# Transformer decoder layer: attention, quantised cross product, low-rank expert feed-forward

A Trainium2 kernel in raw Bass, and a series of changes to it. Each change is traced through the code, then its result is given.

The kernel writes one instruction stream per engine and orders the streams with counting semaphores. Most weights arrive by DMA in the four slots of `raw`; the scalar engine copies each into a high part such as `w_hi`, the vector or pool engine subtracts to get a low part such as `w_lo`, and the tensor engine forms each weight product from high and low parts. Key and query heads are projected four per loop trip, their squares are summed for the RMS norms, and attention then runs over head pairs while value and output weights stream through the same slots. A quantised product with `ctx_q` follows, and then a feed-forward part in which a base product and a routed low-rank expert product accumulate in the same PSUM tensor `p_flat[t]`. The vector engine adds the residual `x_res`, and the sync engine stores the four token tiles.

## The inputs

The reference program's inputs, by name, type and shape:

~~~text
x: float32 [2, 256, 512]
ctx_4096: float32 [2, 512, 512]
L0_attn_Wq: float32 [512, 4096]
L0_attn_bq: float32 [4096]
L0_attn_Wk: float32 [512, 4096]
L0_attn_bk: float32 [4096]
L0_attn_Wv: float32 [512, 4096]
L0_attn_bv: float32 [4096]
L0_attn_Wo: float32 [4096, 512]
L0_attn_bo: float32 [512]
L0_attn_gq: float32 [4096]
L0_attn_gk: float32 [4096]
L0_xattn_x1_scale: float32 [1]
L0_xattn_x1_zp: float32 [1]
L0_xattn_x2_scale: float32 [1]
L0_xattn_x2_zp: float32 [1]
L0_ffn_base_W: float32 [512, 512]
L0_ffn_base_b: float32 [512]
L0_ffn_router_W: float32 [15, 512]
L0_ffn_router_b: float32 [15]
L0_ffn_A: float32 [8, 16, 512]
L0_ffn_B: float32 [8, 512, 16]
L0_ffn_expert_map: int32 [15]
~~~

## The kernel

This version passes the check below. Parts that the changes do not touch are left out, as marked.

~~~python
from contextlib import ExitStack
import concourse.bass as bass
from concourse import mybir
F32 = mybir.dt.float32
F32R = mybir.dt.float32r
BF16 = mybir.dt.bfloat16
I32 = mybir.dt.int32
ALU = mybir.AluOpType
ACT = mybir.ActivationFunctionType
AX = mybir.AxisListType
P = 128
B, S, D = 2, 256, 512
T = B * S
NT = T // P
NC = D // P
SKV = 512
NH, DH = 32, 128
NP = NH // 2
NS = 2 * NH
PW = 2 * DH
INNER = NH * DH
NE, RK, NR = 8, 16, 15
RA = P + NR + 1
EPS_LN, EPS_RMS = 1e-5, 1e-6
ROUND = 12582912.0
WARM_UP = 10
MID = 128.0
QMIN, QMAX = 0.0, 255.0
U1 = 2 * NH
def decoder_layer(nc, x, ctx_t, wk, wq, wv, wo, bk, bq, bv, bo, gk, gq, qscal, ra_w, base_b, router_b, bm_w,
                  expert_map, out):
    st = ExitStack()
    with st:
        def sem(name):
            return st.enter_context(nc.semaphore(name))
        def bank(name, shape, dt=F32):
            return st.enter_context(nc.psum_tensor(name, shape, dt))
        base = (nc.sbuf_base + 63) // 64 * 64
        top = [base]
        def place(name, shape, dt, at=None):
            size = {F32: 4, F32R: 4, BF16: 2, I32: 4}[dt]
            for n in shape[1:]:
                size *= n
            if at is None:
                at = top[0]
                top[0] += (size + 31) // 32 * 32
            return nc.alloc_sbuf_tensor_at(name, shape, dt, offset=at), at
        def here(name, shape, dt, at=None):
            return place(name, shape, dt, at)[0]
        xnt_hi = here("xnt_hi", [P, NC, T], F32R)
# ... lines 51 to 100 left out
        KS = T * 4
# ... lines 102 to 107 left out
        ctx_kept = nc.dram_tensor("ctx_kept", (P, B * NC, SKV), BF16, kind="Internal").ap()
# ... lines 109 to 228 left out
        x2_done = sem("x2_done")
        x3_normed = sem("x3_normed")
        base_b_added = sem("base_b_added")
        rab_hi_done = sem("rab_hi_done")
        rab_lo_done = sem("rab_lo_done")
        x3t_ready = sem("x3t_ready")
        x3_hi_done = sem("x3_hi_done")
        x3_lo_done = sem("x3_lo_done")
        low_rank_ready = sem("low_rank_ready")
        max_taken = sem("max_taken")
        router_exp_done = sem("router_exp_done")
        experts_marked = sem("experts_marked")
        hw_done = sem("hw_done")
        hwt_ready = sem("hwt_ready")
        hwt_hi_done = sem("hwt_hi_done")
        hwt_lo_done = sem("hwt_lo_done")
        y_ready = sem("y_ready")
        out_done = sem("out_done")
        def peeled(n, first, end):
            return isinstance(n, int) and first <= n < end
        def head(a, h):
            return a[:, bass.ds(h, 1), :].rearrange("p a t -> p (a t)")
        def column(a, h):
            return a[:, bass.ds(h, 1)]
        def parts(n):
            return [w[:, n, 0:NC * DH].rearrange("p (c n) -> p c n", c=NC) for w in (w_hi, w_lo)]
        def pair_parts(n):
            return [w[:, n, :].rearrange("p (c n) -> p c n", c=NC) for w in (w_hi, w_lo)]
        block = st.enter_context(nc.Block())
        @block.sync
        def _(sp):
            for t in range(NT):
                sp.dma_start(xin[:, t, :], x[t]).then_inc(x_landed[t], 16)
            for r in range(4):
                sp.dma_start(raw[:, r, :], wk[r]).then_inc(w_landed[r], 16)
            for dst, src in ((bk_c, bk), (bq_c, bq), (bv_c, bv), (g_c, gk), (gq_c, gq)):
                sp.dma_start(dst[:], src).then_inc(const_landed, 16)
            def load_heads(w, i, before):
                for r in range(4):
                    sp.wait_ge(w_lo_dve, before + 4 * i + r - 3)
                    sp.dma_start(raw[:, r, :], w[bass.ds(4 * i + r, 1)].rearrange("a p n -> (a p) n")
                                 ).then_inc(w_landed[r], 16)
# ... lines 271 to 284 left out
            def load_wv(pair, c, n):
                sp.dma_start(raw[:, n, :], wv[bass.ds(2 * pair + c, 1)].rearrange("a p n -> (a p) n")
                             ).then_inc(w_landed[n], 16)
            def load_wo(h):
                sp.dma_start(raw[:, 1, :], wo[bass.ds(h, 1)].rearrange("a p n -> (a p) n")
                             ).then_inc(w_landed[1], 16)
            for n in range(4):
                sp.wait_ge(w_lo_dve, U1 - 3 + n if n < 2 else U1 + n - 1)
                load_wv(n // 2, n % 2, n % 2)
            def pair_loads(p):
                for j in range(3 if peeled(p, NP - 1, NP) else 4):
                    if peeled(p, 0, 1) and j < 2:
                        sp.wait_ge(w_lo_dve, U1 + 3 + j)
                    else:
                        sp.wait_ge(w_lo_pool, 4 * p + j - 1)
                    if j % 2:
                        load_wo(2 * p + j // 2)
                    else:
                        load_wv(p + 2, j // 2, 0)
            pair_loads(0)
            with sp.Fori(1, 8) as p:
                pair_loads(p)
            pair_loads(8)
            pair_loads(9)
            sp.wait_ge(scores_ready, 2 * 18)
            pair_loads(10)
            sp.dma_start(ra_f[:], ra_w).then_inc(ra_landed, 16)
            sp.dma_start(bm_f[:], bm_w).then_inc(bm_landed, 16)
            sp.dma_start(bb_b[:], base_b.partition_broadcast(P)).then_inc(base_b_landed, 16)
            sp.dma_start(rb_b[:], router_b.partition_broadcast(P)).then_inc(router_b_landed, 16)
            sp.dma_start(em_i[:], expert_map.partition_broadcast(P)).then_inc(map_landed, 16)
            pair_loads(11)
            sp.wait_ge(scores_ready, 2 * 22)
            sp.wait_ge(ctx_kept_out, 16)
            sp.dma_start(ctx_q[:], ctx_kept).then_inc(ctx_back, 16)
            for p in range(12, NP - 1):
                pair_loads(p)
            sp.dma_start(wo_last_f[:], wo[NH - 1]).then_inc(wo_last_landed, 16)
            pair_loads(NP - 1)
            for t in range(NT):
                sp.wait_ge(out_done, t + 1)
                sp.dma_start(out[t], xn[:, t, :]).then_inc(stored, 16)
            sp.wait_ge(stored, 16 * NT)
        def column_sums(pe, b):
            if b == 0:
                pe.wait_ge(ctx_back, 16)
                pe.wait_ge(ones_b_made, 1)
            for c in range(NC):
                mm = pe.matmul(p_flat[1 + b], ones_b[:], ctx_q[:, b * NC + c, :], start=(c == 0), stop=(c == NC - 1))
            mm.then_inc(col_sums_ready, 1)
        def add_column_part(pe, t):
            pe.wait_ge(linear_done, t + 1)
            pe.matmul(acc[t][:], ident[:], corr[:, t // 2, :], start=False, stop=True, skip_group_check=True)
        def transpose_q1(pe, t):
            pe.wait_ge(q1_done, t + 1)
            if t >= 2:
                pe.wait_ge(scaled_done, t - 1)
            for c in range(NC):
                mm = pe.transpose(p_flat[2 + t % 2].bitcast(BF16)[:, c * P:(c + 1) * P],
                                  q1[:, t, c * P:(c + 1) * P], ident_b[:])
            mm.then_inc(q1t_ready, 1)
        def quant_product(pe, t):
            pe.wait_ge(q1t_out, t + 1)
            for c in range(NC):
                pe.matmul(p_flat[t % 2], q1t[:, t, c, :], ctx_q[:, t // 2 * NC + c, :], start=(c == 0),
                          stop=(c == NC - 1))
            for c in range(NC):
                mm = pe.matmul(p_flat[2 + t % 2][:, 511:512], q1t[:, t, c, :], ones_b[:, 0:1],
                               start=(c == 0), stop=(c == NC - 1))
            mm.then_inc(product_ready, 1)
        def transpose_x3(pe, t):
            pe.wait_ge(x3_normed, t + 1)
            for c in range(NC):
                mm = pe.transpose(acc[t][:, c * P:(c + 1) * P], xn[:, t, c * P:(c + 1) * P], ident[:])
            mm.then_inc(x3t_ready, 1)
        def low_rank(pe, t):
            pe.wait_ge(x3_lo_done, t + 1)
            if t == 0:
                pe.wait_ge(rab_lo_done, 1)
            hi = ra_hi[:].rearrange("p (c n) -> p c n", c=NC)
            lo = ra_lo[:].rearrange("p (c n) -> p c n", c=NC)
            tt = slice(t * P, (t + 1) * P)
            dst = acc[t][:, 0:RA]
            for c in range(NC):
                pe.matmul(dst, xnt_hi[:, c, tt], hi[:, c, :], start=(c == 0), stop=False)
                pe.matmul(dst, xnt_hi[:, c, tt], lo[:, c, :], start=False, stop=False)
                mm = pe.matmul(dst, xnt_lo[:, c, tt], hi[:, c, :], start=False, stop=(c == NC - 1))
            mm.then_inc(low_rank_ready, 1)
        def base_out(pe, t):
            tt = slice(t * P, (t + 1) * P)
            if t == 0:
                pe.wait_ge(w_lo_pool, NS - 1)
                pe.wait_ge(scaled_done, NT)
            dst = p_flat[t].rearrange("p (g n) -> p g n", g=2)
            for c in range(NC):
                hi, lo = [w[:, :, c * PW:(c + 1) * PW] for w in (w_hi, w_lo)]
                pe.matmul(dst, xnt_hi[:, c, tt], hi, start=(c == 0), stop=False, skip_group_check=True)
                pe.matmul(dst, xnt_hi[:, c, tt], lo, start=False, stop=False, skip_group_check=True)
                pe.matmul(dst, xnt_lo[:, c, tt], hi, start=False, stop=False, skip_group_check=True)
        @block.tensor
        def _(pe):
            pe.wait_ge(consts_made, 1)
            for n in range(WARM_UP):
                pe.matmul(p_flat[0][:, 0:P], ident[:], ones[:], start=True, stop=True)
            for t in range(NT):
                pe.wait_ge(ln_done, t + 1)
                for c in range(NC):
                    mm = pe.transpose(acc[t][:, c * P:(c + 1) * P], xin[:, t, c * P:(c + 1) * P], ident[:])
                mm.then_inc(xt_ready, 1)
            def project(i, r, before):
                u = before + 4 * i + r
                n = r % 2
                pe.wait_ge(w_lo_dve, u + 1)
                if not peeled(u, 0, 2):
                    pe.wait_ge(squared, u - 1)
                hi, lo = parts(n)
                for c in range(NC):
                    pe.matmul(p_flat[2 + n], hi[:, c, :], xnt_hi[:, c, :], start=(c == 0), stop=False)
                    pe.matmul(p_flat[2 + n], lo[:, c, :], xnt_hi[:, c, :], start=False, stop=False)
                    if not peeled(u, 0, 1):
                        mm = pe.matmul(p_flat[2 + n], hi[:, c, :], xnt_lo[:, c, :], start=False,
                                       stop=(c == NC - 1))
                if peeled(u, 0, 1):
                    pe.wait_ge(xt_lo, NT)
                    for c in range(NC):
                        mm = pe.matmul(p_flat[2 + n], hi[:, c, :], xnt_lo[:, c, :], start=False,
                                       stop=(c == NC - 1))
                mm.then_inc(proj_ready, 1)
            def sum_squares(sums, dst, n):
                pe.wait_ge(summed, n)
                for t in range(NT):
                    mm = pe.matmul(dst[:, t:t + 1], sums[:, t * P:(t + 1) * P], ones[:, 0:1],
                                   start=True, stop=True)
                mm.then_inc(ssq_ready, 1)
            pe.wait_ge(xt_hi, NT)
            for r in range(4):
                project(0, r, 0)
            with pe.Fori(1, NH // 4 - 1) as i:
                for r in range(4):
                    project(i, r, 0)
            for r in range(4):
                pe.wait_ge(xb_lo_done, r + 1)
                for part in (xb_hi, xb_lo):
                    mm = pe.matmul(acc[r][:], ident_r[:], part[:, r, :], start=(part is xb_hi), stop=False,
                                   skip_group_check=True)
                mm.then_inc(xb_added, 1)
                project(NH // 4 - 1, r, 0)
            project(0, 0, NH)
            project(0, 1, NH)
            sum_squares(acc_k, p_flat[0], NH)
            project(0, 2, NH)
            project(0, 3, NH)
            pe.wait_ge(diag_made, NT)
            pe.matmul(p_flat[1], ones[:], diag[:].rearrange("p t n -> p (t n)"), start=True, stop=True
                      ).then_inc(rkb_ready, 1)
            with pe.Fori(1, NH // 4) as i:
                for r in range(4):
                    project(i, r, NH)
            def scores(h, b):
                s = 2 * h + b
                if b == 0:
                    pe.wait_ge(kq_lo, 2 * h + 2)
                if not peeled(s, 0, 1):
                    pe.wait_ge(exp_done, 2 * s)
                kb = slice(b * S, (b + 1) * S)
                for a in range(2):
                    qa = slice(b * S + a * P, b * S + (a + 1) * P)
                    pe.matmul(p_s[:, a, :], q_hi[:, qa], k_hi[:, kb], start=True, stop=False)
                    pe.matmul(p_s[:, a, :], q_lo[:, qa], k_hi[:, kb], start=False, stop=False)
                    mm = pe.matmul(p_s[:, a, :], q_hi[:, qa], k_lo[:, kb], start=False, stop=True)
                mm.then_inc(scores_ready, 1)
            def transpose_probs(s, b):
                pe.wait_ge(p_normed, s + 1)
                for m in range(2):
                    for a in range(2):
                        mm = pe.transpose(p_t[:, m, a * P:(a + 1) * P],
                                          probs[:, b, a, m * P:(m + 1) * P], ident[:])
                mm.then_inc(pt_ready, 1)
# ... lines 463 to 561 left out
            base_out(pe, 0)
            transpose_x3(pe, 2)
            low_rank(pe, 1)
            transpose_x3(pe, 3)
            low_rank(pe, 2)
            low_rank(pe, 3)
            base_out(pe, 1)
            base_out(pe, 2)
            pe.wait_ge(hw_done, 1)
            for t in range(NT):
                mm = pe.transpose(acc[0][:, t * P:(t + 1) * P], hw[:, t, :], ident[:])
            mm.then_inc(hwt_ready, 1)
            base_out(pe, 3)
            pe.wait_ge(rab_lo_done, 2)
            pe.wait_ge(hwt_lo_done, 1)
            for t in range(NT):
                y = p_flat[t]
                pe.matmul(y, hwt_hi[:, t, :], bm_hi[:], start=False, stop=False, skip_group_check=True)
                pe.matmul(y, hwt_lo[:, t, :], bm_hi[:], start=False, stop=False, skip_group_check=True)
                pe.matmul(y, hwt_hi[:, t, :], bm_lo[:], start=False, stop=True, skip_group_check=True
                          ).then_inc(y_ready, 1)
        @block.scalar
        def _(act):
            def weights_hi(i, r, before, landed):
                u = before + 4 * i + r
                act.wait_ge(w_landed[r], 16 * (landed + i + 1))
                if not peeled(u, 0, 2):
                    act.wait_ge(proj_ready, u - 1)
                act.copy(w_hi[:, r % 2, 0:NC * DH], raw[:, r, :]).then_inc(w_hi_done, 1)
            def take(i, r, before, dst, bias):
                u = before + 4 * i + r
                act.wait_ge(proj_ready, u + 1)
                if not peeled(u, 0, 2):
                    act.wait_ge(summed, u - 1)
                h = 4 * i + r
                if peeled(u, U1 - 1, U1):
                    act.activation(square[:, r % 2, :], p_flat[2 + r % 2], ACT.Square, bias=column(bias, h)
                                   ).then_inc(squared, 1)
                    act.activation(head(dst, h), p_flat[2 + r % 2], ACT.Identity, bias=column(bias, h))
                else:
                    act.activation(head(dst, h), p_flat[2 + r % 2], ACT.Identity, bias=column(bias, h))
                    act.activation(square[:, r % 2, :], p_flat[2 + r % 2], ACT.Square, bias=column(bias, h)
                                   ).then_inc(squared, 1)
# ... lines 605 to 633 left out
            def pair_weights_hi(n, buf, half_, landed):
                act.wait_ge(w_landed[n], 16 * (NH // 2 + landed))
                act.copy(w_hi[:, buf, half_ * 512:(half_ + 1) * 512], raw[:, n, :]).then_inc(w_hi_done, 1)
            def split_k_hi(h):
                act.copy(k_hi[:], head(k_all, h)).then_inc(kq_hi, 1)
            def split_q_hi(h):
                act.copy(q_hi[:], head(q_all, h)).then_inc(kq_hi, 1)
            def v_half_hi(pair, e, par):
                act.wait_ge(v_ready, 2 * pair + e + 1)
                act.copy(v_hi[:, par, 2 * e:2 * e + 2, :], p_v[:]).then_inc(v_hi_done, 1)
            def exps(h, b):
                s = 2 * h + b
                act.wait_ge(nb_done, s + 1)
                for a in range(2):
                    act.activation(probs[:, b, a, :], p_s[:, a, :], ACT.Exp, bias=nbias[:, b, a:a + 1],
                                   scale=rq_t[:, 2 * b + a:2 * b + a + 1], accum_out=rsum[:, b, a:a + 1]
                                   ).then_inc(exp_done, 1)
# ... lines 651 to 664 left out
            def column_part(b):
                act.wait_ge(col_sums_ready, b + 1)
                act.activation(corr[:, b, :], p_flat[1 + b], ACT.Identity, scale=qc[:, 3:4], bias=qc[:, 6:7]
                               ).then_inc(col_part_done, 1)
            def last_out_hi(b):
                act.wait_ge(pv_done, NS - 1 + b)
                cols = slice(b * S, (b + 1) * S)
                act.activation(o_last_hi[:, cols], (p_o[:] if b == 0 else p_flat[0])[:, cols], ACT.Identity,
                               bias=bv_c[:, NH - 1:NH]).then_inc(o_hi_done, 1)
# ... lines 674 to 718 left out
            act.wait_ge(bm_landed, 16)
            act.copy(bm_hi[:], bm_f[:]).then_inc(rab_hi_done, 1)
            last_out_hi(1)
            column_part(0)
            column_part(1)
            def linear(t):
                act.wait_ge(coef_ready, t // 2 + 1)
                act.activation(xn[:, t, :], acc[t][:], ACT.Identity, scale=cs[:, t:t + 1], bias=cb[:, t:t + 1]
                               ).then_inc(linear_done, 1)
            def q1_out(t):
                act.wait_ge(q1t_ready, t + 1)
                act.copy(q1t[:, t, :, :].rearrange("p c n -> p (c n)"), p_flat[2 + t % 2].bitcast(BF16)[:, 0:D]
                         ).then_inc(q1t_out, 1)
            def scaled(t):
                act.wait_ge(product_ready, t + 1)
                act.activation(rsd[:, t:t + 1], p_flat[2 + t % 2][:, 511:512], ACT.Copy, scale=qc[:, 5:6]
                               ).then_inc(row_part_done, 1)
                act.wait_ge(row_part_done, t + 1)
                act.activation(xn[:, t, :], p_flat[t % 2], ACT.Identity, scale=qc[:, 2:3], bias=rsd[:, t:t + 1]
                               ).then_inc(scaled_done, 1)
            def normalise(t):
                act.wait_ge(coef_ready, 3 + t)
                act.activation(xn[:, t, :], x_res[:, t, :], ACT.Identity, scale=rstd[:, t:t + 1],
                               bias=cb[:, t:t + 1]).then_inc(x3_normed, 1)
            def x3_hi(t):
                act.wait_ge(x3t_ready, t + 1)
                act.copy(xnt_hi[:, :, t * P:(t + 1) * P], acc[t][:].rearrange("p (c n) -> p c n", c=NC)
                         ).then_inc(x3_hi_done, 1)
# ... lines 747 to 768 left out
            act.wait_ge(hwt_ready, 1)
            act.copy(hwt_hi[:].rearrange("p t n -> p (t n)"), acc[0][:]).then_inc(hwt_hi_done, 1)
        @block.gpsimd
        def _(pool):
# ... lines 773 to 787 left out
            def add_square(i, r, before, sums):
                u = before + 4 * i + r
                pool.wait_ge(squared, u + 1)
                if not peeled(u, 0, 1):
                    pool.wait_ge(summed, u)
                pool.tensor_tensor(sums[:], sums[:], square[:, r % 2, :], ALU.add).then_inc(summed, 1)
            for r in range(4):
                add_square(0, r, 0, acc_k)
# ... lines 796 to 800 left out
            for r in range(4):
                add_square(0, r, NH, acc_q)
            with pool.Fori(1, NH // 4) as i:
                for r in range(4):
                    add_square(i, r, NH, acc_q)
            def chunk_lo(dst, hi, slot, n):
                pool.wait_ge(w_hi_done, U1 + n + 1)
                pool.tensor_tensor(dst, raw[:, slot, :], hi, ALU.subtract).then_inc(w_lo_pool, 1)
            def pair_chunk_lo(buf, half_, slot, n):
                cols = slice(half_ * 512, (half_ + 1) * 512)
                chunk_lo(w_lo[:, buf, cols], w_hi[:, buf, cols], slot, n)
            def split_kq_lo(h):
                pool.wait_ge(kq_hi, 2 * h + 1)
                pool.tensor_tensor(k_lo[:], head(k_all, h), k_hi[:], ALU.subtract).then_inc(kq_lo, 1)
                pool.wait_ge(kq_hi, 2 * h + 2)
                pool.tensor_tensor(q_lo[:], head(q_all, h), q_hi[:], ALU.subtract).then_inc(kq_lo, 1)
            pool.wait_ge(ssq_out, 2)
            pool.tensor_tensor(rq_t[:], ssq[:], mhalf[:], ALU.pow).then_inc(rms_done, 1)
            def mark_experts():
                pool.wait_ge(map_landed, 16)
                pool.tensor_copy(emf[:], em_i[:]).then_inc(made, 1)
                pool.wait_ge(made, 6)
                for e in range(NE):
                    ins = pool.tensor_scalar(onehot[:, e, :], emf[:], float(e), None, ALU.is_equal)
                ins.then_inc(experts_marked, 1)
            def split_low_rank():
                pool.wait_ge(rab_hi_done, 1)
                pool.tensor_tensor(ra_lo[:], ra_f[:], ra_hi[:], ALU.subtract).then_inc(rab_lo_done, 1)
                pool.wait_ge(rab_hi_done, 2)
                pool.tensor_tensor(bm_lo[:], bm_f[:], bm_hi[:], ALU.subtract).then_inc(rab_lo_done, 1)
            def pair(p, par, last=False):
                for j in range(4):
                    h = 2 * p + j // 2
                    if j % 2 == 0 and not (last and j == 2):
                        split_kq_lo(h + 1)
                    if last and j == 3:
                        split_low_rank()
                        break
                    if last and j == 2:
                        pool.wait_ge(wo_last_hi_done, 1)
                        pool.tensor_tensor(wo_last_lo[:], wo_last_f[:], wo_last_hi[:], ALU.subtract
                                           ).then_inc(wo_last_done, 1)
                    if j % 2:
                        chunk_lo(wo_lo[:], wo_hi[:], 1, 4 + 4 * p + j)
                    else:
                        pair_chunk_lo(par, j // 2, 0, 4 + 4 * p + j)
                    if peeled(p, NP - 5, NP - 4) and j == 0:
                        pool.memset(ones_b[:], 1.0).then_inc(ones_b_made, 1)
            pair(0, 0)
            with pool.Fori(0, (NP - 6) // 2) as i:
                pair(2 * i + 1, 1)
                pair(2 * i + 2, 0)
            for p in range(NP - 5, NP - 1):
                pair(p, p % 2)
            pair(NP - 1, 1, last=True)
            for g in range(2):
                pool.wait_ge(var_ready, g + 1)
                pool.tensor_tensor(rstd[:, 2 * g:2 * g + 2], vare[:, 2 * g:2 * g + 2], mhalf[:, 0:2], ALU.pow
                                   ).then_inc(rstd_ready, 1)
            mark_experts()
            for t in range(NT):
                pool.wait_ge(var_ready, 3 + t)
                pool.tensor_tensor(rstd[:, t:t + 1], vare[:, t:t + 1], mhalf[:, 0:1], ALU.pow).then_inc(rstd_ready, 1)
            pool.wait_ge(base_b_landed, 16)
            pool.wait_ge(x3_normed, NT)
            for t in range(NT):
                pool.tensor_tensor(x_res[:, t, :], x_res[:, t, :], bb_b[:], ALU.add).then_inc(base_b_added, 1)
        @block.vector
        def _(dve):
            links = 0
            def link(ins):
                nonlocal links
                links += 1
                ins.then_inc(chain, 1)
                dve.wait_ge(chain, links)
            def later(ins):
                nonlocal links
                links += 1
                ins.then_inc(chain, 1)
                return links
            def done(n):
                dve.wait_ge(chain, n)
            def x_stats(t):
                dve.wait_ge(x_landed[t], 16)
                return later(dve.bn_stats(stats[:, t, :], xin[:, t, :]))
            def aggregate(t, n):
                done(n)
                return later(dve.bn_aggr(mv[:, t, :], stats[:, t, :]))
            def x_variance(t, n):
                done(n)
                dve.tensor_scalar(vare[:, t:t + 1], mv[:, t, 1:2], EPS_LN, None, ALU.add).then_inc(ln_var, 1)
            def normalise_x(t):
                dve.wait_ge(ln_rstd, t + 1)
                dve.tensor_scalar(xin[:, t, :], xin[:, t, :], mv[:, t, 0:1], rstd[:, t:t + 1],
                                  ALU.subtract, ALU.mult).then_inc(ln_done, 1)
            st0 = x_stats(0)
            st1 = x_stats(1)
# ... lines 898 to 910 left out
            normalise_x(3)
            def weights_lo(i, r, before):
                dve.wait_ge(w_hi_done, before + 4 * i + r + 1)
                n = r % 2
                dve.tensor_tensor(w_lo[:, n, 0:NC * DH], raw[:, r, :], w_hi[:, n, 0:NC * DH], ALU.subtract
                                  ).then_inc(w_lo_dve, 1)
            def norm_k(i, r):
                h = 4 * i + r
                dve.scalar_tensor_tensor(out=head(k_all, h), in0=head(k_all, h), scalar=column(g_c, h),
                                         in1=rkb[:], op0=ALU.mult, op1=ALU.mult).then_inc(k_normed, 1)
            weights_lo(0, 0, 0)
            for t in range(NT):
                dve.wait_ge(xt_hi, t + 1)
                tt = slice(t * P, (t + 1) * P)
                dve.tensor_tensor(xnt_lo[:, :, tt], acc[t][:].rearrange("p (c n) -> p c n", c=NC),
                                  xnt_hi[:, :, tt], ALU.subtract).then_inc(xt_lo, 1)
            for r in range(1, 4):
                weights_lo(0, r, 0)
# ... lines 929 to 931 left out
            def quant_constants():
                dve.wait_ge(qs_landed, 16)
                dve.reciprocal(qc[:, 0:1], qs_b[:, 0:1])
                dve.reciprocal(qc[:, 1:2], qs_b[:, 2:3])
                dve.tensor_tensor(qc[:, 2:3], qs_b[:, 0:1], qs_b[:, 2:3], ALU.mult)
                dve.tensor_scalar(qc[:, 3:4], qs_b[:, 1:2], -1.0, MID, ALU.mult, ALU.add)
                link(dve.tensor_scalar(qc[:, 4:5], qs_b[:, 3:4], -1.0, MID, ALU.mult, ALU.add))
                link(dve.tensor_tensor(qc[:, 3:4], qc[:, 3:4], qc[:, 2:3], ALU.mult))
                dve.tensor_tensor(qc[:, 5:6], qc[:, 4:5], qc[:, 2:3], ALU.mult)
                link(dve.scalar_tensor_tensor(out=qc[:, 6:7], in0=qc[:, 4:5], scalar=float(D), in1=qc[:, 3:4],
                                              op0=ALU.mult, op1=ALU.mult))
            def quantise_ctx(g, step):
                n = slice(2 * g, 2 * g + 2)
                c = ctx_f[:, n, :]
                if step == 0:
                    dve.wait_ge(ctx_landed[g], 16)
                    dve.tensor_scalar(c, c, qc[:, 1:2], qs_b[:, 3:4], ALU.mult, ALU.add).then_inc(ctx_step, 1)
                elif step == 1:
                    dve.wait_ge(ctx_step, 2 * g + 1)
# ... lines 951 to 955 left out
            def split_x(t, step):
                if step == 0:
                    dve.wait_ge(x_bo_landed, 16 * (NT + 1))
                    dve.tensor_tensor(xb[:, t, :], xb[:, t, :], bo_b[:], ALU.add).then_inc(xb_step, 1)
                elif step == 1:
                    dve.wait_ge(xb_step, 2 * t + 1)
                    dve.tensor_copy(xb_hi[:, t, :], xb[:, t, :]).then_inc(xb_step, 1)
                else:
                    dve.wait_ge(xb_step, 2 * t + 2)
                    dve.tensor_tensor(xb_lo[:, t, :], xb[:, t, :], xb_hi[:, t, :], ALU.subtract
                                      ).then_inc(xb_lo_done, 1)
            for i in range(1, NH // 4):
                for r in range(4):
                    weights_lo(i, r, 0)
                    n = 4 * (i - 1) + r - 3
                    if n < 0:
                        if r == 2:
                            quant_constants()
                    elif n < 12:
                        quantise_ctx(n // 3, n % 3)
                    elif n < 24:
                        split_x(n // 3 - 4, n % 3)
            def mean_squares(src, n):
                dve.wait_ge(ssq_ready, n)
                dve.tensor_scalar(ssq[:], src[:, 0:NT], 1.0 / INNER, EPS_RMS, ALU.mult, ALU.add
                                  ).then_inc(ssq_out, 1)
            for r in range(3):
                weights_lo(0, r, NH)
            mean_squares(p_flat[0], 1)
            weights_lo(0, 3, NH)
            dve.wait_ge(rms_done, 1)
            for t in range(NT):
                dve.tensor_scalar(diag[:, t, :], ident[:], rk_t[:, t:t + 1], None, ALU.mult).then_inc(diag_made, 1)
            weights_lo(1, 0, NH)
            dve.wait_ge(rkb_ready, 1)
            link(dve.tensor_copy(rkb[:], p_flat[1]))
            normed = 0
            for u in range(5, NH):
                weights_lo(u // 4, u % 4, NH)
                for _ in range(2 if u % 5 == 3 else 1):
                    norm_k(normed // 4, normed % 4)
                    normed += 1
            assert normed == NH
            def slot_max(h, b):
                s = 2 * h + b
                dve.wait_ge(scores_ready, s + 1)
                dve.tensor_reduce(nmax[:, b, :], p_s[:], AX.X, ALU.max, negate=True).then_inc(max_done, 1)
                dve.wait_ge(max_done, s + 1)
                dve.tensor_tensor(nbias[:, b, :], nmax[:, b, :], rq_t[:, 2 * b:2 * b + 2], ALU.mult
                                  ).then_inc(nb_done, 1)
            def slot_norm(h, b):
                s = 2 * h + b
                dve.wait_ge(exp_done, 2 * s + 2)
                dve.reciprocal(rinv[:, b, :], rsum[:, b, :]).then_inc(rinv_done, 1)
                dve.wait_ge(rinv_done, s + 1)
                dve.tensor_scalar(probs[:, b, 0, :], probs[:, b, 0, :], rinv[:, b, 0:1], None, ALU.mult)
                dve.tensor_scalar(probs[:, b, 1, :], probs[:, b, 1, :], rinv[:, b, 1:2], None, ALU.mult
                                  ).then_inc(p_normed, 1)
            def v_half_lo(pair, e, par):
                dve.wait_ge(v_hi_done, 2 * pair + e + 1)
                dve.tensor_tensor(v_lo[:, par, 2 * e:2 * e + 2, :], p_v[:], v_hi[:, par, 2 * e:2 * e + 2, :],
                                  ALU.subtract).then_inc(v_lo_done, 1)
            def out_lo(h):
                dve.wait_ge(o_hi_done, h + 1)
                dve.scalar_tensor_tensor(out=o_lo[:], in0=p_o[:], scalar=column(bv_c, h), in1=o_hi[:],
                                         op0=ALU.add, op1=ALU.subtract).then_inc(o_lo_done, 1)
            def first_pairs_lo(n):
                dve.wait_ge(w_hi_done, U1 + n + 1)
                cols = slice(n % 2 * 512, n % 2 * 512 + 512)
                dve.tensor_tensor(w_lo[:, n // 2, cols], raw[:, n % 2, :], w_hi[:, n // 2, cols], ALU.subtract
                                  ).then_inc(w_lo_dve, 1)
# ... lines 1027 to 1039 left out
            def last_out_lo(b):
                dve.wait_ge(o_hi_done, NH + b)
                cols = slice(b * S, (b + 1) * S)
                dve.scalar_tensor_tensor(out=o_last_lo[:, cols], in0=(p_o[:] if b == 0 else p_flat[0])[:, cols],
                                         scalar=bv_c[:, NH - 1:NH], in1=o_last_hi[:, cols], op0=ALU.add,
                                         op1=ALU.subtract).then_inc(o_lo_done, 1)
# ... lines 1046 to 1070 left out
            def pair_stats(g):
                for t in (2 * g, 2 * g + 1):
                    dve.wait_ge(x1_ready, t + 1)
                    n = later(dve.bn_stats(stats[:, t, :], acc[t][:]))
                return n
            def pair_variance(g, n):
                t0 = 2 * g
                done(n)
                later(dve.bn_aggr(mv[:, t0, :], stats[:, t0, :]))
                done(later(dve.bn_aggr(mv[:, t0 + 1, :], stats[:, t0 + 1, :])))
                dve.tensor_scalar(vare[:, t0:t0 + 2], mv[:, t0:t0 + 2, 1], EPS_LN, None, ALU.add
                                  ).then_inc(var_ready, 1)
            def pair_coefficients(g):
                a = slice(2 * g, 2 * g + 2)
                dve.wait_ge(rstd_ready, g + 1)
                link(dve.tensor_scalar(cs[:, a], rstd[:, a], qc[:, 0:1], None, ALU.mult))
                link(dve.tensor_tensor(cm[:, a], mv[:, a, 0], cs[:, a], ALU.mult))
                dve.tensor_scalar(cb[:, a], cm[:, a], -1.0, qs_b[:, 1:2], ALU.mult, ALU.add).then_inc(coef_ready, 1)
            def quantise(t0):
                n = [0, 0]
# ... lines 1091 to 1101 left out
            def second_sum(t):
                dve.wait_ge(scaled_done, t + 1)
                dve.tensor_tensor(x_res[:, t, :], acc[t][:], xn[:, t, :], ALU.add).then_inc(x2_done, 1)
            def stats3(t):
                dve.wait_ge(x2_done, t + 1)
                return later(dve.bn_stats(stats[:, t, :], x_res[:, t, :]))
            def variance3(t, n):
                done(n)
                link(dve.bn_aggr(mv[:, t, :], stats[:, t, :]))
                dve.tensor_scalar(vare[:, t:t + 1], mv[:, t, 1:2], EPS_LN, None, ALU.add).then_inc(var_ready, 1)
            def bias3(t):
                dve.wait_ge(rstd_ready, 3 + t)
                dve.scalar_tensor_tensor(out=cb[:, t:t + 1], in0=mv[:, t, 0:1], scalar=-1.0,
                                         in1=rstd[:, t:t + 1], op0=ALU.mult, op1=ALU.mult).then_inc(coef_ready, 1)
            def x3_lo(t):
                dve.wait_ge(x3_hi_done, t + 1)
                tt = slice(t * P, (t + 1) * P)
                dve.tensor_tensor(xnt_lo[:, :, tt], acc[t][:].rearrange("p (c n) -> p c n", c=NC),
                                  xnt_hi[:, :, tt], ALU.subtract).then_inc(x3_lo_done, 1)
            n = pair_stats(0)
            last_out_lo(1)
# ... lines 1123 to 1154 left out
            def wide(a):
                return a.unsqueeze(2).to_broadcast([P, NT, NR])
# ... lines 1157 to 1169 left out
            link(dve.scalar_tensor_tensor(out=kept[:], in0=cut[:], scalar=0.0, in1=pr[:],
                                          op0=ALU.is_lt, op1=ALU.mult))
            dve.wait_ge(experts_marked, 1)
            for t in range(NT):
                n = later(dve.tensor_tensor(spread[:, t, :, :], kept[:, t, :].unsqueeze(1).to_broadcast([P, NE, NR]),
                                            onehot[:], ALU.mult))
            done(n)
            link(dve.tensor_reduce(gate[:], spread[:], AX.X, ALU.add))
            for t in range(NT):
                ins = dve.scalar_tensor_tensor(out=hw[:, t, :].rearrange("p (e r) -> p e r", e=NE),
                                               in0=acc[t][:, 0:P].rearrange("p (e r) -> p e r", e=NE), scalar=2.0,
                                               in1=gate[:, t, :].unsqueeze(2).to_broadcast([P, NE, RK]),
                                               op0=ALU.mult, op1=ALU.mult)
            ins.then_inc(hw_done, 1)
            dve.wait_ge(hwt_hi_done, 1)
            dve.tensor_tensor(hwt_lo[:].rearrange("p t n -> p (t n)"), acc[0][:],
                              hwt_hi[:].rearrange("p t n -> p (t n)"), ALU.subtract).then_inc(hwt_lo_done, 1)
            for t in range(NT):
                dve.wait_ge(base_b_added, t + 1)
                dve.wait_ge(y_ready, t + 1)
                dve.tensor_tensor(xn[:, t, :], p_flat[t], x_res[:, t, :], ALU.add).then_inc(out_done, 1)
def kernel(**inputs):
    import numpy as np
    from concourse import bacc
    from concourse.bass_utils import run_bass_kernel_spmd
    a = {k: np.asarray(v) for k, v in inputs.items()}
    def per_head(w):
        return np.ascontiguousarray(w.reshape(NC, P, NH, DH).transpose(2, 1, 0, 3)).reshape(NH, P, NC * DH)
    def per_pair(w):
        n = w.shape[1] // PW
        t = w.reshape(2, 2, P, n, PW).transpose(3, 0, 2, 1, 4)
        return np.ascontiguousarray(t).reshape(2 * n, P, 2 * PW)
    def columns(v):
        return np.ascontiguousarray(v.reshape(NH, DH).T)
    wv_base = np.concatenate([a["L0_attn_Wv"], a["L0_ffn_base_W"].T], axis=1)
    a_r = np.concatenate([a["L0_ffn_A"].reshape(NE * RK, D), a["L0_ffn_router_W"],
                          np.zeros((1, D), np.float32)], axis=0)
    arrays = {
        "in_x": a["x"].reshape(NT, P, D),
        "in_ctx": np.ascontiguousarray(a["ctx_4096"].reshape(B * NC, P, SKV).transpose(1, 0, 2)),
        "in_wk": per_head(a["L0_attn_Wk"]),
        "in_wq": per_head(a["L0_attn_Wq"]),
        "in_wv": per_pair(wv_base),
        "in_wo": a["L0_attn_Wo"].reshape(NH, DH, D),
        "in_bk": columns(a["L0_attn_bk"]),
        "in_bq": columns(a["L0_attn_bq"]),
        "in_bv": columns(a["L0_attn_bv"]),
        "in_bo": a["L0_attn_bo"],
        "in_gk": columns(a["L0_attn_gk"]),
        "in_gq": columns(a["L0_attn_gq"]),
        "in_qs": np.concatenate([a["L0_xattn_x1_scale"], a["L0_xattn_x1_zp"], a["L0_xattn_x2_scale"],
                                 a["L0_xattn_x2_zp"]]),
        "in_ra": np.ascontiguousarray(a_r.T.reshape(NC, P, RA).transpose(1, 0, 2)).reshape(P, NC * RA),
        "in_bb": a["L0_ffn_base_b"],
        "in_rb": a["L0_ffn_router_b"],
        "in_bm": np.ascontiguousarray(a["L0_ffn_B"].transpose(0, 2, 1)).reshape(NE * RK, D),
        "in_em": a["L0_ffn_expert_map"],
    }
    nc = bacc.Bacc("TRN2", target_bir_lowering=False, num_devices=1)
    args = [nc.dram_tensor(k, v.shape, mybir.dt.from_np(v.dtype), kind="ExternalInput").ap()
            for k, v in arrays.items()]
    y = nc.dram_tensor("out_y", (NT, P, D), F32, kind="ExternalOutput").ap()
    decoder_layer(nc, *args, y)
    r = run_bass_kernel_spmd(nc, [arrays], core_ids=[0])
    return r.results[0]["out_y"].reshape(B, S, D)
~~~

## The check

Each version is built for the chip and then run in the instruction-level simulator with its race detector on. The run must end, and the outputs must be finite and agree with the reference within bounds. A version can fail by a data race (a PSUM bank conflict among them), a semaphore race, a deadlock, NaN or inf, wrong values, a read of memory that it has not written, or a refusal by the build. The simulator fills memory that was never written with NaN and refuses most reads of bytes that still belong to an earlier tile.

## Change 1, to the kernel above

~~~diff
--- before.py
+++ after.py
@@ -244,6 +244,9 @@
         hwt_lo_done = sem("hwt_lo_done")
         y_ready = sem("y_ready")
         out_done = sem("out_done")
+        def out_parts():
+            whole = [(t, slice(0, D)) for t in range(NT - 1)]
+            return whole + [(NT - 1, slice(0, D // 2)), (NT - 1, slice(D // 2, D))]
         def peeled(n, first, end):
             return isinstance(n, int) and first <= n < end
         def head(a, h):
@@ -321,10 +324,10 @@
                 pair_loads(p)
             sp.dma_start(wo_last_f[:], wo[NH - 1]).then_inc(wo_last_landed, 16)
             pair_loads(NP - 1)
-            for t in range(NT):
-                sp.wait_ge(out_done, t + 1)
-                sp.dma_start(out[t], xn[:, t, :]).then_inc(stored, 16)
-            sp.wait_ge(stored, 16 * NT)
+            for n, (t, cols) in enumerate(out_parts()):
+                sp.wait_ge(out_done, n + 1)
+                sp.dma_start(out[t][:, cols], xn[:, t, cols]).then_inc(stored, 16)
+            sp.wait_ge(stored, 16 * (NT + 1))
         def column_sums(pe, b):
             if b == 0:
                 pe.wait_ge(ctx_back, 16)
@@ -574,11 +577,11 @@
             base_out(pe, 3)
             pe.wait_ge(rab_lo_done, 2)
             pe.wait_ge(hwt_lo_done, 1)
-            for t in range(NT):
-                y = p_flat[t]
-                pe.matmul(y, hwt_hi[:, t, :], bm_hi[:], start=False, stop=False, skip_group_check=True)
-                pe.matmul(y, hwt_lo[:, t, :], bm_hi[:], start=False, stop=False, skip_group_check=True)
-                pe.matmul(y, hwt_hi[:, t, :], bm_lo[:], start=False, stop=True, skip_group_check=True
+            for t, cols in out_parts():
+                y = p_flat[t][:, cols]
+                pe.matmul(y, hwt_hi[:, t, :], bm_hi[:, cols], start=False, stop=False, skip_group_check=True)
+                pe.matmul(y, hwt_lo[:, t, :], bm_hi[:, cols], start=False, stop=False, skip_group_check=True)
+                pe.matmul(y, hwt_hi[:, t, :], bm_lo[:, cols], start=False, stop=True, skip_group_check=True
                           ).then_inc(y_ready, 1)
         @block.scalar
         def _(act):
@@ -1184,10 +1187,11 @@
             dve.wait_ge(hwt_hi_done, 1)
             dve.tensor_tensor(hwt_lo[:].rearrange("p t n -> p (t n)"), acc[0][:],
                               hwt_hi[:].rearrange("p t n -> p (t n)"), ALU.subtract).then_inc(hwt_lo_done, 1)
-            for t in range(NT):
+            for n, (t, cols) in enumerate(out_parts()):
                 dve.wait_ge(base_b_added, t + 1)
-                dve.wait_ge(y_ready, t + 1)
-                dve.tensor_tensor(xn[:, t, :], p_flat[t], x_res[:, t, :], ALU.add).then_inc(out_done, 1)
+                dve.wait_ge(y_ready, n + 1)
+                dve.tensor_tensor(xn[:, t, cols], p_flat[t][:, cols], x_res[:, t, cols], ALU.add
+                                  ).then_inc(out_done, 1)
 def kernel(**inputs):
     import numpy as np
     from concourse import bacc
~~~

The last tile's final matmuls, addition and store are split into two column halves, listed by a new helper `out_parts`. Two things are to be checked: whether the vector engine's read of one half of `p_flat[NT - 1]` is kept apart from matmul writes to the same bank, and whether the counts of `y_ready`, `out_done`, `stored` and `base_b_added` match the parts they guard.

`p_flat[NT - 1]` receives 512 fp32 columns, 2,048 bytes per partition, which is one PSUM bank. For the last tile `out_parts` gives columns 0 to 255, then 256 to 511. The tensor engine raises `y_ready` to 4 with the third matmul of the first half and goes on to three matmuls into the second half with no wait between. At that same count `dve.wait_ge(y_ready, n + 1)` with n = 3 lets the vector engine read the first half. The bytes are disjoint, yet both accesses cover all 128 partitions of one bank. The Trainium skill's page on PSUM says that two engines may not use one bank and quadrant at once, reads included; the chip does not arbitrate, and such a read can return wrong data. The fourth addition and the fifth part's matmuls are unordered on that bank.

The counts themselves agree: five parts, `y_ready` and `out_done` awaited at 1 to 5, `stored` at 16 × 5 = 80, and `base_b_added` at 4 for both halves. Counting parts does not keep the two engines off the bank.

Verdict: it fails with a data race.

Result: the version failed with a data race.

~~~text
PsumBankConflict: PSUM bank conflict (core 0): DVE READ(p_o) and the earlier PE WRITE(p_o) both use PSUM bank 7, partitions 0-31, and nothing orders them: the earlier instruction is PE instruction #3178 and engine DVE is only synchronized with PE instructions through #3175. Two engines may not access one 2048-byte PSUM bank within the same 32-partition quadrant at the same time, reads included and whether or not their bytes overlap (here partitions 0-127 on PE and 0-127 on DVE): the bank is one single-ported RAM per partition and the hardware does not arbitrate. On trn2 the NEFF runs to completion and NRT reports TRAINIUM_NC_ERROR_TYPE_PSUM_COLLISION (NRT_EXEC_COMPLETED_WITH_ERR, code 1004), a colliding read can return corrupted data and a colliding Activation or DVE write is mostly dropped; measured for every pairing of a PE write, an Activation read or write and a DVE read or write in one block, clean across quadrants and across banks. Order the two with a semaphore wait, or put them on different banks. (neuron-cc's scheduler fences such pairs, in a pass concourse does not run; Tile serializes the accesses to each PSUM bank.)
[cut]
~~~

## Change 2, to the kernel above

~~~diff
--- before.py
+++ after.py
@@ -821,7 +821,7 @@
                 pool.tensor_copy(emf[:], em_i[:]).then_inc(made, 1)
                 pool.wait_ge(made, 6)
                 for e in range(NE):
-                    ins = pool.tensor_scalar(onehot[:, e, :], emf[:], float(e), None, ALU.is_equal)
+                    ins = pool.tensor_scalar(onehot[:, e, :], emf[:], float(e), 2.0, ALU.is_equal, ALU.mult)
                 ins.then_inc(experts_marked, 1)
             def split_low_rank():
                 pool.wait_ge(rab_hi_done, 1)
~~~

The expert comparison that fills `onehot` gains a second operation, multiplying the result by 2.0. Two things are to be checked: whether the factor of 2.0 enters exactly once on the path from `onehot` through `spread` and `gate` to `hw`, and whether `experts_marked` still covers all `NE` writes of `onehot` before the vector engine reads them.

`hw` is written by a `scalar_tensor_tensor` with `scalar=2.0` and two multiplications: the low-rank product in `acc[t]`, times 2.0, times `gate`. `gate` is a sum over `spread`, and `spread` is `kept` times `onehot`. With `onehot` at 0 or 1 the path carries one factor of 2.0. The new `tensor_scalar` stores 0 or 2.0, so `spread` and `gate` double and `hw` carries 2.0 × 2.0 = 4.0. The transpose, the `hwt_hi` and `hwt_lo` split and the `bm_hi` and `bm_lo` products are linear, so each output gains a second whole copy of its expert term, while `base_out` and `x_res` are unchanged. That is a factor of two on one term, not rounding.

The loop issues `NE` = 8 writes on the pool engine, and the last carries `experts_marked`. The Trainium skill's GPSIMD pages have each core take instructions in order and an instruction complete when all eight cores are done, so that increment covers all eight. `dve.wait_ge(experts_marked, 1)` precedes the first `spread`. The order holds; the values are wrong.

Verdict: it gives wrong values.

Result: the version gave wrong values.

~~~text
output 0 (2, 256, 512): relative error 8.105e-02 (under 2e-2 is asked for); farthest at (0, 196, 309): 12.712376594543457 for 4.388144493103027
~~~

## Change 3, to the kernel above

~~~diff
--- before.py
+++ after.py
@@ -375,12 +375,14 @@
             if t == 0:
                 pe.wait_ge(w_lo_pool, NS - 1)
                 pe.wait_ge(scaled_done, NT)
-            dst = p_flat[t].rearrange("p (g n) -> p g n", g=2)
-            for c in range(NC):
-                hi, lo = [w[:, :, c * PW:(c + 1) * PW] for w in (w_hi, w_lo)]
-                pe.matmul(dst, xnt_hi[:, c, tt], hi, start=(c == 0), stop=False, skip_group_check=True)
-                pe.matmul(dst, xnt_hi[:, c, tt], lo, start=False, stop=False, skip_group_check=True)
-                pe.matmul(dst, xnt_lo[:, c, tt], hi, start=False, stop=False, skip_group_check=True)
+            for g in range(2):
+                hi, lo = pair_parts(g)
+                dst = p_flat[t][:, g * PW:(g + 1) * PW]
+                for c in range(NC):
+                    pe.matmul(dst, xnt_hi[:, c, tt], hi[:, c, :], start=(g == 0 and c == 0), stop=False,
+                              skip_group_check=True)
+                    pe.matmul(dst, xnt_hi[:, c, tt], lo[:, c, :], start=False, stop=False, skip_group_check=True)
+                    pe.matmul(dst, xnt_lo[:, c, tt], hi[:, c, :], start=False, stop=False, skip_group_check=True)
         @block.tensor
         def _(pe):
             pe.wait_ge(consts_made, 1)
~~~

In `base_out`, each matmul over both column groups becomes two matmuls, one per group, with weights from `pair_parts` and `start` set only on the first group's first matmul. Two things are to be checked: whether the second group's first matmul overwrites its half of `p_flat[t]` rather than adding to old data, and whether `pair_parts(g)` yields the same weight columns as the former slices.

`start=(g == 0 and c == 0)` marks one matmul per tile, into columns 0 to 255 of `p_flat[t]`. Its stationary operand `xnt_hi[:, c, tt]` has 128 columns, so it writes 128 partitions, all four quadrants. The Trainium skill's page on PSUM states that such a matmul clears the written-bits of the whole 2 KiB bank in the quadrants it touches, and that one without the flag overwrites where a bit is clear and adds where it is set. The 512 fp32 columns are that bank, so columns 256 to 511 are clear when `g` = 1 begins: its first matmul overwrites and the other eleven add. None of them clears group 0's bits, so the later `y` matmuls add to both halves.

Each buffer of `w_hi` and `w_lo` is filled as two halves of 512 columns, 1,024 in all. `pair_parts(g)` cuts them into `NC` = 4 runs of 256, so `hi[:, c, :]` is `c * PW:(c + 1) * PW` of buffer `g`, the former slice. The old `(g n)` view put buffer `g` at column 256 × `g`, where the new `dst` starts.

Verdict: it passes the check.

Result: the version passed the check.

## Change 4, to the kernel above

~~~diff
--- before.py
+++ after.py
@@ -862,8 +862,8 @@
                 pool.wait_ge(var_ready, 3 + t)
                 pool.tensor_tensor(rstd[:, t:t + 1], vare[:, t:t + 1], mhalf[:, 0:1], ALU.pow).then_inc(rstd_ready, 1)
             pool.wait_ge(base_b_landed, 16)
-            pool.wait_ge(x3_normed, NT)
-            for t in range(NT):
+            for t in range(NT):
+                pool.wait_ge(x3_normed, t + 1)
                 pool.tensor_tensor(x_res[:, t, :], x_res[:, t, :], bb_b[:], ALU.add).then_inc(base_b_added, 1)
         @block.vector
         def _(dve):
~~~

The pool engine's addition of `bb_b` into `x_res` now waits on `x3_normed` tile by tile instead of once for all tiles. Two things are to be checked: whether `x3_normed` at `t + 1` guarantees that `normalise(t)` has finished reading `x_res[:, t, :]`, and whether every other reader of that tile's old value, such as `stats3`, has finished by then.

`normalise(t)` reads `x_res[:, t, :]`, writes `xn[:, t, :]` and carries `.then_inc(x3_normed, 1)` on that same activation, so the increment fires when the read is over. The unchanged `transpose_x3` takes `xn[:, t, :]` after `pe.wait_ge(x3_normed, t + 1)`, so tile t is the count's increment t + 1. The pool's `pool.wait_ge(x3_normed, t + 1)` therefore stands behind the scalar engine's read of the tile that the next line overwrites.

`stats3(t)` reads the tile on the vector engine; `variance3` waits for it through `done(n)`, links `bn_aggr`, and only then raises `var_ready`. Two increments come from `pair_variance` and four from `variance3`. The pool waits for `var_ready` at 3 to 6 in its `rstd` loop, ahead of these additions in its own queue, so all four `stats3` reads are over before the first addition. `second_sum(t)`, which wrote the tile, precedes `stats3(t)` by `x2_done`. The final addition must see the new value: it waits for `base_b_added` at `t + 1`, and the pool still makes one increment per tile in ascending order.

Verdict: it passes the check.

Result: the version passed the check.

## Change 5, on top of change 3

~~~diff
--- before.py
+++ after.py
@@ -435,10 +435,10 @@
             project(0, 1, NH)
             sum_squares(acc_k, p_flat[0], NH)
             project(0, 2, NH)
-            project(0, 3, NH)
             pe.wait_ge(diag_made, NT)
             pe.matmul(p_flat[1], ones[:], diag[:].rearrange("p t n -> p (t n)"), start=True, stop=True
                       ).then_inc(rkb_ready, 1)
+            project(0, 3, NH)
             with pe.Fori(1, NH // 4) as i:
                 for r in range(4):
                     project(i, r, NH)
@@ -864,8 +864,8 @@
                 pool.wait_ge(var_ready, 3 + t)
                 pool.tensor_tensor(rstd[:, t:t + 1], vare[:, t:t + 1], mhalf[:, 0:1], ALU.pow).then_inc(rstd_ready, 1)
             pool.wait_ge(base_b_landed, 16)
-            pool.wait_ge(x3_normed, NT)
-            for t in range(NT):
+            for t in range(NT):
+                pool.wait_ge(x3_normed, t + 1)
                 pool.tensor_tensor(x_res[:, t, :], x_res[:, t, :], bb_b[:], ALU.add).then_inc(base_b_added, 1)
         @block.vector
         def _(dve):
@@ -984,7 +984,6 @@
             for r in range(3):
                 weights_lo(0, r, NH)
             mean_squares(p_flat[0], 1)
-            weights_lo(0, 3, NH)
             dve.wait_ge(rms_done, 1)
             for t in range(NT):
                 dve.tensor_scalar(diag[:, t, :], ident[:], rk_t[:, t:t + 1], None, ALU.mult).then_inc(diag_made, 1)
~~~

The key-norm broadcast matmul moves ahead of `project(0, 3, NH)`, the `weights_lo(0, 3, NH)` call before the `rms_done` wait is removed, and the `x_res` bias add waits per tile. Two things are to be checked: whether every query unit's `w_lo` is written and counted in `w_lo_dve` before its `project`, and whether `x3_normed` at `t + 1` covers all reads of `x_res[:, t, :]`.

Key units raise `w_lo_dve` to 32. In the query half the vector engine now calls `weights_lo` for r = 0 to 2, for `(1, 0)` and for `u` = 5 to 31: 31 calls for 32 units, 63 in all. Unit 35 gets no low part. `project(0, 3, NH)` waits for 36, which unit 36's call supplies, and uses unit 33's leftover in `w_lo[:, 1]`. That is a wrong value, compared only once the run ends.

The run does not end. Pool chunks are numbered from 4, so `first_pairs_lo` splits chunks 0 to 3 and lifts the count to 67. `pair_loads(0)` passes `j` = 0 at `U1 + 3` = 67, then waits at `j` = 1 for 68. The sync queue stops: `load_wo(0)` is never issued, the pool's `wo_lo` chunk 5 stays at `w_hi_done` 70, and the stores behind that wait never start.

For `x_res`, `normalise(t)` raises `x3_normed` when its read is over, and the pool's earlier wait for `var_ready` at 6 covers `stats3`. That place holds.

Verdict: it deadlocks.

Result: the version deadlocked.

~~~text
DeadlockException: Deadlock detected!
simulate(): machine quiescent with 34 timeline(s) still parked — deadlock:
  core 0 I-2731: parked on SemWait { wait: SyncWait { sync_type: semaphore, id: 136, ant_name: Some("pt_ready"), wait_mode: sem_ge_imm, wait_value: Some(2), wait_reg: None }, receive_overhead_ns: 8 }
  core 0 I-2733: parked on DeviceAcquire { device: Engine { engine: Activation, component: WAIT_STAGE }, role: OTHER, parts: DeviceParts { mask: 65535, mode: 0 } }
  core 0 I-2734: parked on DeviceAcquire { device: Engine { engine: Activation, component: WAIT_STAGE }, role: OTHER, parts: DeviceParts { mask: 65535, mode: 0 } }
  core 0 I-2736: parked on DeviceAcquire { device: Engine { engine: Activation, component: WAIT_STAGE }, role: OTHER, parts: DeviceParts { mask: 65535, mode: 0 } }
[cut]
~~~
